# Final combine of the expert rows: three of eight slots load the second half into its own buffer and the vector engine adds it

A Trainium2 kernel in raw Bass, reviewed for correctness before it was run.

## The reference

~~~python
import numpy as np
import jax
import jax.numpy as jnp
def _softmax(x, axis=-1):
    return jax.nn.softmax(x, axis=axis)
def _gelu(x):
    return jax.nn.gelu(x, approximate=True)
def _silu(x):
    return jax.nn.silu(x)
def _sigmoid(x):
    return jax.nn.sigmoid(x)
def _layernorm(x, axis=-1, eps=1e-05):
    m = jnp.mean(x, axis=axis, keepdims=True)
    v = jnp.var(x, axis=axis, keepdims=True)
    return (x - m) / jnp.sqrt(v + eps)
def _scatter_add(tgt, idx, src, axis=0):
    return tgt.at[idx].add(src)
def _segment_sum(src, seg, n):
    return jax.ops.segment_sum(src, seg, n)
kernel_name = 'mk_adaln_d1_jaxref_r4_5d569c'
def setup_inputs(seed: int=0):
    np.random.seed(seed)
    _w = jnp.asarray
    def _L0_attn_setup():
        import jax, jax.numpy as jnp
        import numpy as np
        HEAD_DIM = 128
        HIDDEN_DIM = 256
        B, S = (4, 1024)
        key = jax.random.key(seed)
        k_x, k_q, k_k, k_v, k_o = jax.random.split(key, 5)
        scale = 1.0 / np.sqrt(HIDDEN_DIM)
        return {'x': jax.random.normal(k_x, (B, S, HIDDEN_DIM), dtype=jnp.float32), 'head_dim_mask': jnp.ones((HEAD_DIM,), dtype=jnp.int32), 'w_q': jax.random.normal(k_q, (HIDDEN_DIM, HEAD_DIM), dtype=jnp.float32) * scale, 'w_k': jax.random.normal(k_k, (HIDDEN_DIM, HEAD_DIM), dtype=jnp.float32) * scale, 'w_v': jax.random.normal(k_v, (HIDDEN_DIM, HEAD_DIM), dtype=jnp.float32) * scale, 'w_o': jax.random.normal(k_o, (HEAD_DIM, HIDDEN_DIM), dtype=jnp.float32) * (1.0 / np.sqrt(HEAD_DIM))}
    _L0_attn_in = _L0_attn_setup()
    def _L0_ffn_setup():
        import jax, jax.numpy as jnp
        import numpy as np
        B, S, H = (2, 512, 256)
        E_ROUTED = 8
        TOP_K = 2
        I = 512
        key = jax.random.key(seed)
        ks = jax.random.split(key, 9)
        s = 0.02
        return {'x': jax.random.normal(ks[0], (B, S, H), dtype=jnp.float32), 'shared_gate': jax.random.normal(ks[1], (I, H), dtype=jnp.float32) * s, 'shared_up': jax.random.normal(ks[2], (I, H), dtype=jnp.float32) * s, 'shared_down': jax.random.normal(ks[3], (H, I), dtype=jnp.float32) * s, 'gate_w': jax.random.normal(ks[4], (E_ROUTED, H, I), dtype=jnp.float32) * s, 'up_w': jax.random.normal(ks[5], (E_ROUTED, H, I), dtype=jnp.float32) * s, 'down_w': jax.random.normal(ks[6], (E_ROUTED, I, H), dtype=jnp.float32) * s, 'router_w': jax.random.normal(ks[7], (E_ROUTED, H), dtype=jnp.float32) * s, 'routing_bias': jnp.zeros((E_ROUTED,), dtype=jnp.float32)}
    _L0_ffn_in = _L0_ffn_setup()
    _L0_c = _w((lambda *s: np.random.randn(*s).astype(np.float32) * 0.05)(4, 256))
    _L0_wmod = _w((lambda *s: np.random.randn(*s).astype(np.float32) * 0.05)(256, 6 * 256) * 256 ** (-0.5))
    _d = {'L0_attn_x': _L0_attn_in['x'], 'L0_attn_head_dim_mask': _L0_attn_in['head_dim_mask'], 'L0_attn_w_q': _L0_attn_in['w_q'], 'L0_attn_w_k': _L0_attn_in['w_k'], 'L0_attn_w_v': _L0_attn_in['w_v'], 'L0_attn_w_o': _L0_attn_in['w_o'], 'L0_ffn_shared_gate': _L0_ffn_in['shared_gate'], 'L0_ffn_shared_up': _L0_ffn_in['shared_up'], 'L0_ffn_shared_down': _L0_ffn_in['shared_down'], 'L0_ffn_gate_w': _L0_ffn_in['gate_w'], 'L0_ffn_up_w': _L0_ffn_in['up_w'], 'L0_ffn_down_w': _L0_ffn_in['down_w'], 'L0_ffn_router_w': _L0_ffn_in['router_w'], 'L0_ffn_routing_bias': _L0_ffn_in['routing_bias'], 'L0_c': _L0_c, 'L0_wmod': _L0_wmod}
    _x0 = _d['L0_attn_x']
    _d['L0_attn_x'] = jax.random.normal(jax.random.fold_in(jax.random.key(seed), 1), (4, 2048, 256), dtype=_x0.dtype)
    del _x0
    return _d
def reference(L0_attn_x, L0_attn_head_dim_mask, L0_attn_w_q, L0_attn_w_k, L0_attn_w_v, L0_attn_w_o, L0_ffn_shared_gate, L0_ffn_shared_up, L0_ffn_shared_down, L0_ffn_gate_w, L0_ffn_up_w, L0_ffn_down_w, L0_ffn_router_w, L0_ffn_routing_bias, L0_c, L0_wmod):
    def _L0_attn_ref(x, head_dim_mask, w_q, w_k, w_v, w_o):
        import jax, jax.numpy as jnp
        import numpy as np
        HEAD_DIM = 128
        HIDDEN_DIM = 256
        B, S = (4, 1024)
        q = jnp.einsum('bsh,hd->bsd', x, w_q)
        k = jnp.einsum('bsh,hd->bsd', x, w_k)
        v = jnp.einsum('bsh,hd->bsd', x, w_v)
        scale = 1.0 / jnp.sqrt(jnp.asarray(HEAD_DIM, dtype=x.dtype))
        scores = jnp.einsum('bqd,bkd->bqk', q, k) * scale
        A = jax.nn.softmax(scores, axis=-1)
        h = jnp.einsum('bqk,bkd->bqd', A, v)
        h = h * head_dim_mask.astype(h.dtype)
        y = jnp.einsum('bsd,dh->bsh', h, w_o)
        return y
    def _L0_ffn_ref(x, shared_gate, shared_up, shared_down, gate_w, up_w, down_w, router_w, routing_bias):
        import jax, jax.numpy as jnp
        import numpy as np
        B, S, H = (2, 512, 256)
        E_ROUTED = 8
        TOP_K = 2
        I = 512
        b, s, h = x.shape
        shared = jnp.einsum('bsi,hi->bsh', jax.nn.silu(jnp.einsum('bsh,ih->bsi', x, shared_gate)) * jnp.einsum('bsh,ih->bsi', x, shared_up), shared_down)
        logits = jnp.einsum('bsh,eh->bse', x, router_w) + routing_bias
        probs = jax.nn.sigmoid(logits)
        scores, indices = jax.lax.top_k(probs, TOP_K)
        scores = scores / jnp.sum(scores, axis=-1, keepdims=True)
        t = b * s
        xf = x.reshape(t, h)
        idx = indices.reshape(t, TOP_K)
        sc = scores.reshape(t, TOP_K)
        w = jnp.zeros((t, E_ROUTED), dtype=x.dtype)
        w = w.at[jnp.arange(t)[:, None], idx].add(sc)
        g = jax.nn.silu(jnp.einsum('th,ehi->tei', xf, gate_w))
        u = jnp.einsum('th,ehi->tei', xf, up_w)
        combined = jnp.einsum('tei,eih,te->th', g * u, down_w, w)
        return shared + combined.reshape(b, s, h)
    x = L0_attn_x
    mod = (_silu(L0_c) @ L0_wmod).reshape(L0_c.shape[0], 6, 1, -1)
    sa, ca, ga, sb, cb, gb = (mod[:, 0], mod[:, 1], mod[:, 2], mod[:, 3], mod[:, 4], mod[:, 5])
    ga = (2 * (ga >= 0) - 1) * jnp.maximum(jnp.abs(ga), 0.25)
    gb = (2 * (gb >= 0) - 1) * jnp.maximum(jnp.abs(gb), 0.25)
    h = _layernorm(x, axis=-1) * (1 + ca) + sa
    x = x + ga * _L0_attn_ref(h, L0_attn_head_dim_mask, L0_attn_w_q, L0_attn_w_k, L0_attn_w_v, L0_attn_w_o)
    h = _layernorm(x, axis=-1) * (1 + cb) + sb
    x = x + gb * _L0_ffn_ref(h, L0_ffn_shared_gate, L0_ffn_shared_up, L0_ffn_shared_down, L0_ffn_gate_w, L0_ffn_up_w, L0_ffn_down_w, L0_ffn_router_w, L0_ffn_routing_bias)
    return x
_drawn_inputs = setup_inputs
def setup_inputs(seed=0):
    import zlib
    import numpy as np
    out = dict(_drawn_inputs(seed))
    spreads = {'L0_ffn_routing_bias': (0.0, 0.8)}
    factors = {'L0_attn_w_q': 3.309,
     'L0_attn_w_k': 3.311,
     'L0_attn_w_v': 3.154,
     'L0_attn_w_o': 3.13,
     'L0_ffn_shared_gate': 8.0,
     'L0_ffn_shared_up': 8.0,
     'L0_ffn_shared_down': 8.0,
     'L0_ffn_gate_w': 8.0,
     'L0_ffn_up_w': 8.0,
     'L0_ffn_down_w': 8.0,
     'L0_ffn_router_w': 8.0,
     'L0_c': 2.892,
     'L0_wmod': 2.89}
    for name, (base, spread) in spreads.items():
        noise = np.random.default_rng([zlib.crc32(name.encode()), seed]).standard_normal(out[name].shape)
        drawn = base * np.exp(spread * noise) if base else spread * noise
        out[name] = jnp.asarray(drawn.astype(out[name].dtype))
    for name, factor in factors.items():
        out[name] = (out[name] * factor).astype(out[name].dtype)
    return out
~~~

## The kernel before

This version passed the check below.

Parts that the change does not touch are left out, as marked.

~~~python
from contextlib import ExitStack
from itertools import chain
import numpy as np
import concourse.bass as bass
from concourse import mybir
F32 = mybir.dt.float32
F32R = mybir.dt.float32r
BF16 = mybir.dt.bfloat16
I32 = mybir.dt.int32
U32 = mybir.dt.uint32
ALU = mybir.AluOpType
ACT = mybir.ActivationFunctionType
AX_X = mybir.AxisListType.X
P = 128
EPS = 1e-5
FLOOR = 0.25
ds = bass.ds
def product(pe, out, l_hi, l_lo, r_hi, r_lo, first=True, last=True):
    pe.matmul(out, l_hi, r_hi, start=first, stop=False)
    pe.matmul(out, l_hi, r_lo, start=False, stop=False)
    return pe.matmul(out, l_lo, r_hi, start=False, stop=last)
def hold(eng, d, semaphore, value):
    eng.wait_ge(semaphore, value)
    eng.sem_inc(d.passed, 1)
def attention_phase(nc, d, x, cT_in, wmod, wqkv, wo, mask, router_w, router_bias):
    NB, S, H = x.shape
    D = P
    HC = H // P
    NT = S // P
    GQ = 256
    NG = S // GQ
    ALL = NB * NG
    SCALE = float(D) ** -0.5
    PAIR = 1024
    HALF = NT // 2
    RING = 3 * HALF
    QS = NG + 1
    with ExitStack() as ctx:
        sb = lambda n, s, t: ctx.enter_context(nc.sbuf_tensor(n, s, t))
        sem = lambda n: ctx.enter_context(nc.semaphore(n))
        s_pair = [ctx.enter_context(nc.psum_tensor(f"s_pair{i}", [P, PAIR], F32)) for i in range(2)]
        t_pair = ctx.enter_context(nc.psum_tensor("t_pair", [P, PAIR], F32))
        o_bank = ctx.enter_context(nc.psum_tensor("o_bank", [P, 512], F32))
        y_bank = ctx.enter_context(nc.psum_tensor("y_bank", [P, 512], F32))
        rows, ident = d.mod_rows, d.ident
        W = d.piece
        region = lambda n, s, t, o: nc.alloc_sbuf_tensor_at(n, s, t, offset=o)
        at = lambda k: d.z_at + 4 * S * k
        kT_hi, kT_lo = ([region(f"{n}{a}", [P, S], F32R, at(4 * a + k)) for a in range(2)]
                        for k, n in enumerate(("kT_hi", "kT_lo")))
        v_hi, v_lo = ([region(f"{n}{a}", [P, NT, D], F32R, at(4 * a + k + 2)) for a in range(2)]
                      for k, n in enumerate(("v_hi", "v_lo")))
        at = lambda k: d.w_shared_at + 4 * k
        XS = region("XS", [P, 3, 2, H], F32, at(0))
# ... lines 55 to 73 left out
        XR = sb("XR", [P, 3, 2, H], F32)
# ... lines 75 to 94 left out
        pT_lo = sb("pT_lo", [P, RING, GQ], F32R)
        early_hi = pT_hi[:, 0:NT, :].rearrange("p (m c) q -> p m c q", c=HC)
        early_lo = pT_lo[:, 0:NT, :].rearrange("p (m c) q -> p m c q", c=HC)
        assert nc.sbuf_base <= d.xT_at
        qT_hi = sb("qT_hi", [P, QS, GQ], F32R)
        qT_lo = sb("qT_lo", [P, QS, GQ], F32R)
        assert nc.sbuf_base >= d.xT_at + 48 * H
        PIECES = len(d.matrices)
# ... lines 103 to 122 left out
        x_v = x.rearrange("b (p t) h -> b p t h", p=P)
        x1_v = d.x1.rearrange("(b p t) h -> b p t h", p=P, t=NT)
        block = ctx.enter_context(nc.Block())
        has_m = lambda m: m < ALL
# ... lines 127 to 148 left out
        def ring(G, k):
            return (NT * G + k) % RING
        def two_tiles(ap):
            return ap.rearrange("p (t d) -> p t d", d=D)
# ... lines 153 to 414 left out
        def _(pe):
# ... lines 416 to 517 left out
            def values(G, h):
# ... lines 519 to 526 left out
                for k in range(HALF * h, HALF * h + HALF):
                    mm = product(pe, o_bank[:, 0:GQ], v_hi[b % 2][:, k, :], v_lo[b % 2][:, k, :],
                                 pT_hi[:, ring(G, k), :], pT_lo[:, ring(G, k), :], k == 0, k == NT - 1)
                if h == 1:
                    mm.then_inc(o_mm, 1)
# ... lines 532 to 761 left out
def inside(n, count):
    return not isinstance(n, int) or 0 <= n < count
def gated_blocks(ctx, nc, d, tag, count, H, I):
    HC, IC = H // P, I // P
    HALF_IC = IC // 2
    f = Namespace()
    sb = lambda n, s, t: ctx.enter_context(nc.sbuf_tensor(f"{tag}_{n}", s, t))
    sem = lambda n: ctx.enter_context(nc.semaphore(f"{tag}_{n}"))
    f.bank = [ctx.enter_context(nc.psum_tensor(f"{tag}_bank{i}", [P, 512], F32)) for i in range(8)]
# ... lines 771 to 793 left out
    def pe_turn_rows(pe, m, columns, rows, ready, value, free=None, taken=0):
        pe.wait_ge(ready, value)
        if free is not None:
            pe.wait_ge(free, taken)
        elif inside(m - 1, count):
# ... lines 799 to 879 left out
def both_halves(d, m, k):
    H = d.row - 4
# ... lines 882 to 897 left out
def turn_rows_of(pe, d, bank, m):
    HC = (d.row - 4) // P
# ... lines 900 to 912 left out
def join_statistics(dve, d, b):
    tb = slice(d.TB * b, d.TB * b + d.TB)
    mean = lambda k: d.stats1[:, tb, 3 * k + 1]
    second = lambda k: d.stats1[:, tb, 3 * k + 2]
    gap, both, squares = d.mean_gap[:, tb], d.mean_sum[:, tb], d.squares[:, tb]
    dve.tensor_tensor(gap, mean(0), mean(1), ALU.subtract).then_inc(d.moments, 1)
    dve.tensor_tensor(both, mean(0), mean(1), ALU.add).then_inc(d.moments, 1)
    dve.tensor_tensor(squares, second(0), second(1), ALU.add).then_inc(d.moments, 1)
    dve.wait_ge(d.moments, 5 * b + 3)
    dve.scalar_tensor_tensor(out=gap, in0=gap, scalar=(d.row - 4) / 4.0, in1=gap,
                             op0=ALU.mult, op1=ALU.mult).then_inc(d.moments, 1)
    dve.wait_ge(d.moments, 5 * b + 4)
    dve.tensor_tensor(squares, squares, gap, ALU.add).then_inc(d.moments, 1)
def deviations(pool, d, b):
    tb = slice(d.TB * b, d.TB * b + d.TB)
    pool.wait_ge(d.moments, 5 * b + 5)
    pool.tensor_scalar(d.mean_gap[:, tb], d.squares[:, tb], 1.0 / (d.row - 4), EPS, ALU.mult, ALU.add
                       ).then_inc(d.rstd_done, 1)
    pool.wait_ge(d.rstd_done, 2 * b + 1)
    pool.tensor_tensor(d.rstd[:, tb], d.mean_gap[:, tb], d.minus_half[:], ALU.pow).then_inc(d.rstd_done, 1)
def offsets(dve, d, first, last):
    tb = slice(d.TB * first, d.TB * last + d.TB)
    dve.wait_ge(d.rstd_done, 2 * last + 2)
    dve.scalar_tensor_tensor(out=d.offset[:, tb], in0=d.mean_sum[:, tb], scalar=-0.5, in1=d.rstd[:, tb],
                             op0=ALU.mult, op1=ALU.mult).then_inc(d.offset_done, 1)
def keep_busy(pe, d, out, n):
    for _ in range(n):
        pe.matmul(out[:, 0:4 * P].rearrange("p (k n) -> p k n", k=4), d.before[:],
                  d.ones[:].unsqueeze(1).to_broadcast([P, 4, P]), start=True, stop=True)
def columns_of(parts, lo_at, o, n):
    return lambda c: parts[:, o + n * c:o + n * c + n], lambda c: parts[:, lo_at + o + n * c:lo_at + o + n * c + n]
def ffn_phase(nc, d, out):
    E, I, W, ROW = d.E, d.I, d.piece, d.row
    H = ROW - 4
    HC, IC = H // P, I // P
    NB, NT, TB = d.NB, d.NT, d.TB
    T = P * NT
    STEPS = d.steps
    ALL = STEPS + d.extra
    B = d.blocks
    NP = d.pairs
    L0 = ALL + 2 * NP
    LATE = NT - ALL
    GROUPS = len(d.groups)
    GS = STEPS // GROUPS
    RING = d.ring
    C = 2
    CHUNKS = NT // C
    SLOTS = 8
    FIRST = 4
    chunk_order, chunks_of = [], []
    resting = iter(range((ALL + FIRST) // C))
    for i in range(LATE):
        chunks_of.append([])
        goal = len(chunk_order) + (0 if i < 4 else 1 if i % 2 and i > 9 else 2)
        if i >= FIRST + 4 and i % 2 == 0:
            chunks_of[i].append((ALL + i - 4) // C)
        while len(chunk_order) + len(chunks_of[i]) < goal:
            chunks_of[i].append(next(resting))
        first = len(chunk_order)
        chunk_order += chunks_of[i]
        chunks_of[i] = list(range(first, len(chunk_order)))
    assert len(chunk_order) == CHUNKS - 2
    chunk_order += [CHUNKS - 1, CHUNKS - 2]
    assert sorted(chunk_order) == list(range(CHUNKS))
    PIECE = I
    PIECES = 4 * W // PIECE
    Z, rows = d.Z, d.mod_rows
    with ExitStack() as ctx:
        sb = lambda n, s, t: ctx.enter_context(nc.sbuf_tensor(n, s, t))
        sem = lambda n: ctx.enter_context(nc.semaphore(n))
        f = gated_blocks(ctx, nc, d, "f", L0 + LATE, H, I)
        w_hi_done, w_lo_done = sem("w_hi_done"), sem("w_lo_done")
        x_bank, l_bank, r_bank = f.bank[3], f.bank[6], f.bank[7]
        rw_both, bias = d.rw_both, d.bias_col
        rw_hi = rw_both[:, :, 0:E]
        spare = d.spare
        SLOT = 2 * GS * ROW
        in_slot = lambda ap: ap.rearrange("p (s t h) -> p s t h", s=2, t=GS)
        of_two = lambda ap: ap.rearrange("p (a n) -> p a n", a=2)
        more, more_at = d.more, d.more_at
        h_rows = d.h_rows = [d.h_rows[0]] + [in_slot(part[:, o:o + SLOT])
                                             for part, o in ((spare, 4 * W), (more, 0), (more, SLOT))]
        early_norm, early_vt, early_gys = (of_two(spare[:, SLOT + 2 * H * k:SLOT + 2 * H * k + 2 * H]) for k in range(3))
        assert SLOT + 6 * H <= 4 * W
        gys = [early_gys, of_two(more[:, 0:2 * H])]
        f.fourth = [nc.alloc_sbuf_tensor_at(n, [P, I], F32R, offset=more_at + 4 * (2 * H + I * k))
                    for k, n in enumerate(("aT_hi3", "aT_lo3"))]
        o = 2 * H + 2 * I
        late_norm = of_two(more[:, o:o + 2 * H])
        assert o + 2 * H <= SLOT
        h = more[:, SLOT:SLOT + 4 * ROW].rearrange("p (s t h) -> p s t h", s=2, t=2)
        o = SLOT + 4 * ROW
        y, late_vt = (of_two(more[:, o + 2 * H * k:o + 2 * H * k + 2 * H]) for k in range(2))
        assert o + 4 * H <= 2 * SLOT
        rstd, offset = d.rstd, d.offset
        ride = sb("ride", [P, 2, 2, 4], F32)
        is_first = sb("is_first", [P, 2, 2], F32)
        score = sb("score", [P, 2, 2], F32)
        goes_to = sb("goes_to", [P, 2, 2], I32)
        slots = d.w_all[:, 0, 0:SLOTS * C * H].bitcast(F32).rearrange("p (r t h) -> p r t h", r=SLOTS, t=C)
        three = lambda n, t=F32: sb(n, [P, GS, 2, E], t)
        logits, probs = three("logits"), three("probs")
        logits_T = sb("logits_T", [2 * E, 4 * P], F32)
        same, coded, pick1, rest, pick2 = (three(n) for n in ("same", "coded", "pick1", "rest", "pick2"))
        chosen_bf = three("chosen_bf", BF16)
        slot = rest
        best1, code1, best2, code2, total, gap, place2 = (
            sb(n, [P, GS, 2], F32) for n in ("best1", "code1", "best2", "code2", "total", "gap", "place2"))
        base = sb("base", [P, GROUPS + 1, E], F32)
        place_i = sb("place_i", [P, 2, NT], I32)
        count = sb("count", [P, E], F32)
        nblocks = sb("nblocks", [P, E], F32)
        ends = sb("ends", [P, E], F32)
        starts = sb("starts", [P, E + 1], F32)
        moved = sb("moved", [P, E + 1], F32)
        jump = sb("jump", [P, E], F32)
        PLAN_GROUP = GROUPS - 4
        behind = h_rows[PLAN_GROUP % RING].rearrange("p s t h -> p (s t h)")[:, 0:B * E].rearrange(
            "p (m e) -> p m e", e=E)
        over = behind[:, 0:d.most, :].rearrange("p m e -> p (m e)").rearrange("p (e m) -> p e m", e=E)
        moved_by = sb("moved_by", [P, B], F32)
        PACKS = NP // 2 + 1
        expert_of = sb("expert_of", [1, B + 1], F32)
        packed = sb("packed", [1, PACKS], F32)
        free_i = sb("free_i", [1, E], I32)
        x_loaded, gate_loaded = d.x_loaded, sem("s_gate_loaded")
        router_split, offset_done = d.router_split, d.offset_done
        norm_done, scaled_done, rows_ready = d.norm_done, d.scaled_done, d.rows_ready
        single_done, vt_done = sem("single_done"), sem("f_vt_done")
        gy_done = sem("gy_done")
        logit_mm, logit_copied, logit_turned = sem("logit_mm"), sem("logit_copied"), sem("logit_turned")
        logit_done, prob_done = sem("logit_done"), sem("prob_done")
        route, rank_mm, placed = sem("route"), sem("rank_mm"), sem("placed")
        sent = [sem(f"sent{i}") for i in range(RING)]
        free_known, padded, plan = sem("free_known"), sem("padded"), sem("plan")
        h_in = [sem("h_in0"), sem("h_in1")]
        y_sent = [sem("y_sent0"), sem("y_sent1")]
        y_copied, ride_done, told = sem("y_copied"), sem("ride_done"), sem("told")
        y_in = [sem(f"y_in{i}") for i in range(SLOTS)]
        y_sum = [sem(f"y_sum{i}") for i in range(SLOTS)]
        gated_done, out_done, stored = sem("gated"), sem("out_done"), sem("stored")
        block = ctx.enter_context(nc.Block())
        CHOSEN = 12
        SCORED = CHOSEN + 6
        ROUTE = SCORED + 6
        PLAN = 20 + E - 1
        ONCE = 16 * 2 * 2 * GS
        LOG_E = E.bit_length() - 1
        shared_weights = [columns_of(d.w_shared, 3 * W, W * k, n) for k, n in enumerate((I, I, H))]
        y_v = d.y_rows[0:2 * T, :].rearrange("(k p t) h -> k p t h", k=2, p=P)
        half = lambda j, par: j // 2 if isinstance(j, int) else (j - par) // 2
        SPLIT_AT = STEPS + 6
        def at(j):
            return slice(j, j + 1) if isinstance(j, int) else ds(j, 1)
        def pairs(eng, step):
            for j in range(4):
                step(j, j % 2)
            with eng.Fori(2, NP // 2 - 1) as i:
                step(2 * i, 0)
                step(2 * i + 1, 1)
            for j in range(NP // 2 * 2 - 2, NP):
                step(j, j % 2)
        def experts(eng, j):
            at_pack = at(j // 2 if isinstance(j, int) else half(j, 0))
            packed = eng.value_load(d.table[0:1, 1, at_pack], min_val=0, max_val=E ** 4 - 1)
            return [(packed >> (LOG_E * k)) & (E - 1) for k in range(4)]
        def raw_half(e, n):
            parts = d.w_all[:, ds(e & 1, 1) if not isinstance(e, int) else slice(e, e + 1), 0:2 * W].bitcast(F32)
            return parts.rearrange("p o (a n) -> p (o a) n", n=I)[:, :, I // 2 * n:I // 2 * n + I // 2]
        def of_half(t, n):
            return t[:, :, I // 2 * n:I // 2 * n + I // 2]
        def place_of(j, par, n):
            return ALL + 2 * j + n, ALL + 2 * par + n
        def home(m):
            return m % 3 if m < ALL else (0, 3, 1, 2)[(m - ALL) % 4]
        def step_of(s):
            return STEPS + s if s < d.extra else L0 + s - d.extra
        def single_norm(s):
            return early_norm[:, s % 2, :] if s < d.extra else late_norm[:, s % 2, :]
        def single_vt(s):
            return early_vt[:, s % 2, :] if s < d.extra else late_vt[:, s % 2, :]
        def shared_count(m):
            return m + 1 if m < ALL else ALL + m - L0 + 1
# ... lines 1097 to 1099 left out
        def _(sp):
# ... lines 1101 to 1103 left out
                for k in range(HC):
                    src = d.mod_d.rearrange("o (b j c p) -> p (o j) c b", b=NB, j=4, c=HC)[:, j + 1, k, :]
                    sp.dma_start(d.mod_cols[:, j, k, :], src, allow_slow_non_contiguous=True).then_inc(gate_loaded, 16)
            for semaphore, value in d.x1_stored:
                sp.wait_ge(semaphore, value)
            for b in range(NB):
                if b not in d.first_half:
                    d.load_rows(sp, b)
            sp.wait_ge(d.s_const, d.n_tables)
            sp.dma_start(d.x_rows[d.spare_row:d.spare_row + 2 * P * E, :].rearrange("(e p) h -> p e h", p=P),
                         d.pad[:].unsqueeze(1).to_broadcast([P, 2 * E, ROW])).then_inc(padded, 16)
            def load_weights(e, k, n):
                o = n * k
                part, at_w = (o // W) % 2, o % W
                src = d.raw[e][part] if o < 2 * W else d.w_parts[(3 + e) // 3, :, part, W * ((3 + e) % 3):W * ((3 + e) % 3) + W]
                sp.dma_start(d.w_all[:, e % 2, o:o + n].bitcast(F32), src[:, at_w:at_w + n]).then_inc(d.w_ready, 16)
            for k in range(4):
                load_weights(0, k, W)
            sp.wait_ge(free_known, 1)
            for e in range(E):
                row = sp.value_load(free_i[0:1, e:e + 1], min_val=0, max_val=d.all_rows - 2 * P)
                sp.dma_start(d.x_rows[ds(row, 2 * P), :].rearrange("(e p) h -> p e h", p=P),
                             d.pad[:].unsqueeze(1).to_broadcast([P, 2, ROW])).then_inc(padded, 16)
            for b in range(NB):
                sp.wait_ge(x_loaded[b], 16)
            sp.wait_ge(gate_loaded, 80)
            sp.wait_ge(plan, PLAN)
            sp.wait_ge(f.xT_mm, ALL)
            sp.wait_ge(gy_done, ALL)
            sp.wait_ge(sent[0], ONCE * (GROUPS // RING))
            sp.wait_ge(d.w_ready, 64)
            for e in range(1, E):
                if e >= 2:
                    end = sp.value_load(d.ends_i[0:1, e - 2:e - 1], min_val=0, max_val=2 * NP)
                    hold(sp, d, f.y_mm, end + ALL)
                for k in range(PIECES):
                    load_weights(e, k, PIECE)
                    sp.wait_ge(d.w_ready, 16 * (PIECES * (e - 1) + k + 1) + 64)
            def load(k):
                n = C * chunk_order[k]
                sp.dma_start(slots[:, k % SLOTS], y_v[0, :, n:n + C, :]).then_inc(y_in[k % SLOTS], 16)
            sp.wait_ge(f.y_mm, L0)
            for t in range(2):
                sp.wait_ge(y_sent[t], 16 * NP)
            for k in range(SLOTS):
                load(k)
            for k in range(CHUNKS):
                if k == CHUNKS - 2:
                    continue
                sp.wait_ge(out_done, k + 1)
                n = C * chunk_order[k]
                sp.dma_start(out[n // TB, :, n % TB:n % TB + C, :], Z[:, d.home(n):d.home(n) + C, :]
                             ).then_inc(stored, 16)
                if k + SLOTS < CHUNKS:
                    load(k + SLOTS)
            n = C * chunk_order[CHUNKS - 2]
            for t in range(C):
                sp.wait_ge(gy_done, ALL + FIRST + t + 1)
                sp.dma_start(out[n // TB, :, n % TB + t, :], Z[:, d.home(n + t), :]).then_inc(stored, 16)
            sp.wait_ge(stored, 16 * (CHUNKS - 1 + C))
        @block.gpsimd
        def _(pool):
            d.set_tables(pool)
            deviations(pool, d, NB - 1)
            for g, (first, size) in enumerate(d.groups):
                pool.wait_ge(rows_ready, first + size)
                pool.wait_ge(placed, 2 * g + 2)
                for i in range(size):
                    for part in range(2):
                        n = STEPS * part + first + i
                        for k in range(2):
                            pool.indirect_dma_start(
                                d.x_rows, bass.IndirectOffsetOnAxis(ap=place_i[:, k, n:n + 1], axis=0),
                                h_rows[g % RING][:, part, i, :], None).then_inc(sent[g % RING], 16)
            pool.wait_ge(padded, 16 * (E + 1))
            pool.wait_ge(plan, PLAN)
            for i in range(RING):
                pool.wait_ge(sent[i], ONCE * (GROUPS // RING))
            def load(j, par):
                row = pool.value_load(d.table[0:1, 0, at(j)], min_val=0, max_val=d.all_rows - 2 * P)
                pool.dma_start(h[:, par, :, :], d.x_rows[ds(row, 2 * P), :].rearrange("(p t) h -> p t h", t=2)
                               ).then_inc(h_in[par], 16)
            def scatter(j, par):
                for t in range(2):
                    if t == 1 or inside(j - 1, NP):
                        hold(pool, d, y_sent[1 - t], 16 * j + 16 * t)
                    hold(pool, d, y_copied, 2 * j + t + 1)
                    pool.indirect_dma_start(d.y_rows, bass.IndirectOffsetOnAxis(ap=goes_to[:, par, t:t + 1], axis=0),
                                            y[:, t, :], None).then_inc(y_sent[t], 16)
            def step(j, par):
                if inside(j + 2, NP):
                    pool.wait_ge(ride_done, j + 1)
                    hold(pool, d, f.xT_mm, 2 * j + ALL + 2)
                    load(j + 2, par)
                if inside(j - 1, NP):
                    scatter(j - 1, 1 - par)
            load(0, 0)
            load(1, 1)
            pairs(pool, step)
            scatter(NP - 1, (NP - 1) % 2)
            for k in range(CHUNKS):
                n = C * chunk_order[k]
                pool.wait_ge(y_in[k % SLOTS], 16 * (k // SLOTS + 1))
                pool.dma_start(slots[:, k % SLOTS], y_v[1, :, n:n + C, :], accum_op=ALU.add
                               ).then_inc(y_sum[k % SLOTS], 16)
        @block.scalar
        def _(act):
            def normalise(m):
                if m % TB == 0:
                    act.wait_ge(offset_done, m // TB + 1)
                    for k in (m // TB, m // TB + NB // 2):
                        act.wait_ge(x_loaded[k], 16)
                g = m // GS
                if m % GS == 0 and g >= RING:
                    act.wait_ge(sent[g % RING], ONCE * (g // RING))
                normalise_rows(act, d, m)
            def normalise_single(s):
                if s >= 2:
                    act.wait_ge(f.xT_mm, step_of(s - 2) + 1)
                n = STEPS + s
                act.activation(single_norm(s), Z[:, d.home(n), :], ACT.Identity, scale=rstd[:, n:n + 1],
                               bias=offset[:, n:n + 1]).then_inc(single_done, 1)
            def single_high(s):
                m = step_of(s)
                b = (STEPS + s) // TB
                act.wait_ge(f.xT_mm, m + 1)
                if s == 0:
                    act.wait_ge(gate_loaded, 80)
                if s >= 2:
                    act.wait_ge(f.xT_lo_done, step_of(s - 2) + 1)
                for c in range(HC):
                    act.activation(single_vt(s)[:, P * c:P * c + P], x_bank[:, P * c:P * c + P], ACT.Identity,
                                   scale=d.mod_cols[:, 1, c, b:b + 1], bias=d.mod_cols[:, 0, c, b:b + 1]
                                   ).then_inc(vt_done, 1)
                act.wait_ge(vt_done, HC * s + HC)
                act.activation(f.pair_rows(f.xT_hi, m), single_vt(s).rearrange("p (c t) -> p c t", t=P),
                               ACT.Copy).then_inc(f.xT_hi_done, 1)
            def split_high(j, n, e):
                if isinstance(e, int):
                    act.wait_ge(sent[1], ONCE * (GROUPS // RING))
                    act.wait_ge(d.w_ready, 64)
                else:
                    act.wait_ge(f.up_mm, 2 * j + (ALL + n - 1))
# ... lines 1247 to 1281 left out
            def step(j, par):
# ... lines 1283 to 1302 left out
                if inside(j - 1, NP):
                    output(j - 1, 1 - par, 1)
                if not inside(j + 1, NP):
                    single_high(d.extra + 1)
                f.act_silu(act, m1)
# ... lines 1308 to 1322 left out
        def _(pe):
# ... lines 1324 to 1357 left out
            def turn(m):
# ... lines 1359 to 1362 left out
                else:
                    s = tile_of(m) - STEPS
                    after_single = s not in (0, d.extra)
                    f.pe_turn_rows(pe, m, HC, lambda c: single_norm(s)[:, P * c:P * c + P], single_done, s + 1,
                                   vt_done if after_single else None, HC * s)
# ... lines 1368 to 1370 left out
            def down_two(j, par, e):
                m, k = place_of(j, par, 0)
                columns = lambda o: lambda c: d.w_all[:, ds(e & 1, 1), o + H * c:o + H * c + H]
                pe.wait_ge(f.aT_lo_done, m + 2)
                for t in range(2):
# ... lines 1376 to 1447 left out
        def _(dve):
# ... lines 1449 to 1525 left out
            def routing(n):
                g, i = (n - GS + 1) // GS, (n - GS + 1) % GS
                if 0 <= g < GROUPS and not (g == GROUPS - 1 and i == 3):
                    (choose_first, choose_second, scores, place)[i](g)
                if g == GROUPS - 1 and i == 2:
# ... lines 1531 to 1557 left out
            def plan_experts():
                op(dve.tensor_reduce(expert_of[:, 1:], behind[0:1, :, 0:E - 1], AX_X, ALU.add))
                by_pair = expert_of[:].rearrange("o (i two) -> o i two", two=2)
                digit = [by_pair[:, 0:PACKS, 0], by_pair[:, 0:PACKS, 1],
                         by_pair[:, 1:PACKS + 1, 0], by_pair[:, 1:PACKS + 1, 1]]
                so_far = digit[3]
                for k in (2, 1, 0):
                    op(dve.scalar_tensor_tensor(out=packed[:], in0=so_far, scalar=float(E), in1=digit[k],
                                                op0=ALU.mult, op1=ALU.add))
                    so_far = packed[:]
                op(dve.tensor_copy(d.table[:, 1, 0:PACKS], packed[:]))
            def plan_moves():
                op(dve.tensor_tensor(behind, behind, jump[:].unsqueeze(1).to_broadcast([P, B, E]), ALU.mult))
            def plan_rows():
                op(dve.tensor_reduce(moved_by[:], behind, AX_X, ALU.add))
                op(dve.tensor_tensor(d.block_rows[:], c.own_rows[:],
                                     moved_by[:, 0:NP].unsqueeze(2).to_broadcast([P, NP, 2]), ALU.add))
                op(dve.tensor_copy(d.table[:, 0, 0:NP], d.block_rows[0:1, :, 0]))
                op(dve.tensor_tensor(d.ends_i[:], ends[0:1], ends[0:1], ALU.add))
                assert p[0] == PLAN, p[0]
            def rides(j, par):
                if inside(j - 2, NP):
                    dve.wait_ge(told, 4 * j - 4)
                dve.wait_ge(h_in[par], 16 * half(j, par) + 16)
                dve.tensor_copy(ride[:, par, :, :], h[:, par, :, H:H + 4]).then_inc(ride_done, 1)
            def tell(j, par):
                dve.wait_ge(ride_done, j + 1)
                if inside(j - 2, NP):
                    hold(dve, d, y_sent[1], 16 * j - 16)
                rows_of = d.block_rows[:, at(j), :].rearrange("p o t -> p (o t)")
                dve.tensor_tensor(is_first[:, par, :], ride[:, par, :, 1], rows_of, ALU.is_equal).then_inc(told, 1)
                dve.wait_ge(told, 4 * j + 1)
                dve.scalar_tensor_tensor(out=goes_to[:, par, :], in0=is_first[:, par, :], scalar=-float(T),
                                         in1=ride[:, par, :, 0], op0=ALU.mult, op1=ALU.add).then_inc(told, 1)
                dve.tensor_tensor(score[:, par, :], is_first[:, par, :], ride[:, par, :, 3], ALU.mult).then_inc(told, 1)
                dve.wait_ge(told, 4 * j + 3)
                dve.tensor_tensor(score[:, par, :], score[:, par, :], ride[:, par, :, 2], ALU.add).then_inc(told, 1)
            def split_low(j, n, e):
                dve.wait_ge(w_hi_done, 2 * j + n + 1)
                dve.tensor_tensor(of_half(d.w_cur_lo, n), raw_half(e, n), of_half(d.w_cur_hi, n).bitcast(F32),
                                  ALU.subtract).then_inc(w_lo_done, 1)
            def gate_chunk(k):
                dve.wait_ge(y_sum[k % SLOTS], 16 * (k // SLOTS + 1))
                c = chunk_order[k]
                if ALL + FIRST <= C * c < NT - C:
                    dve.wait_ge(f.y_out, shared_count(L0 + C * c + C - 1 - ALL))
                gate = rows[:, C * c // TB, 0:H].unsqueeze(1).to_broadcast([P, C, H])
                dve.tensor_tensor(slots[:, k % SLOTS], slots[:, k % SLOTS], gate, ALU.mult).then_inc(gated_done, 1)
            def output_chunk(k):
                n = C * chunk_order[k]
                own = Z[:, d.home(n):d.home(n) + C, :]
                dve.wait_ge(gy_done, min(ALL + FIRST, max(ALL, n + C)))
                dve.wait_ge(gated_done, k + 1)
                dve.tensor_tensor(own, own, slots[:, k % SLOTS], ALU.add).then_inc(out_done, 1)
            def add_late(i):
                k = chunk_order.index((ALL + i) // C)
                m = L0 + i
                dve.wait_ge(f.y_mm, m + 1)
                dve.wait_ge(y_sum[k % SLOTS], 16 * (k // SLOTS + 1))
                part = slots[:, k % SLOTS, (ALL + i) % C, :]
                dve.tensor_tensor(part, f.y_bank[m % 2][:, 0:H], part, ALU.add).then_inc(f.y_out, 1)
            dve.tensor_copy(base[:, 0, :], d.first_row[:, 0:E]).then_inc(d.base_set, 1)
            scale(2)
            shift(2)
            d.last_statistics()
            dve.wait_ge(d.stats1_done, NT)
            join_statistics(dve, d, NB - 1)
            for n in range(ALL):
                if n == 2:
                    offsets(dve, d, NB - 1, NB - 1)
                if n + 3 < STEPS:
                    scale(n + 3)
                if n >= 3:
                    gated(n - 3)
                if n + 3 < STEPS:
                    shift(n + 3)
                if n >= 3:
                    shared_out(n - 3)
                if n >= 1:
                    f.dve_pair_products_low(dve, n - 1, home(n - 1))
                if n + 2 < STEPS:
                    f.dve_both_low(dve, n + 2, n + 2)
                elif n + 2 < ALL:
                    single_low(n + 2 - STEPS)
                elif n + 1 == ALL:
                    rides(0, 0)
                    f.dve_two_low(dve, ALL, ALL // 2 % 2)
                routing(n)
                if n == STEPS + 1:
                    dve.tensor_copy(free_i[:], base[0:1, GROUPS, :]).then_inc(free_known, 1)
                f.dve_products(dve, n, f.up_home(n))
                if n in (SPLIT_AT, SPLIT_AT + 1):
                    split_low(0, n - SPLIT_AT, 0)
                if n < STEPS and n % 2 == 0:
                    add_logits(n)
                if n == STEPS + 2:
                    plan_counts()
                if n == STEPS + 3:
                    plan_ends()
                    plan_starts()
                if n == STEPS + 4:
# ... lines 1659 to 1694 left out
            for i in range(LATE):
                m = L0 + i
                if 3 <= i < 3 + FIRST:
                    gated(m - 3)
                    shared_out(m - 3)
# ... lines 1700 to 1708 left out
            last = L0 + LATE - 1
            gate_chunk(CHUNKS - 2)
            output_chunk(CHUNKS - 2)
            f.dve_pair_products_low(dve, last, home(last))
            add_late(LATE - 3)
            gate_chunk(CHUNKS - 1)
            output_chunk(CHUNKS - 1)
            for m in (last - 1, last):
                gated(m)
                dve.wait_ge(out_done, CHUNKS - 1)
                shared_out(m)
def constants(nc, d, sb, sem, E, NBLK):
# ... lines 1721 to 1747 left out
    def set_tables(pool):
        H = d.row - 4
# ... lines 1750 to 1753 left out
        pool.iota(c.own_rows[:], pattern=[[2 * P, d.pairs], [1, 2]], base=0, channel_multiplier=2,
                  allow_small_or_imprecise_dtypes=True).then_inc(d.s_const, 1)
        count(d.tokens[:], 1, d.NT, P * d.NT, d.NT)
        pool.memset(d.pad[:, 0:H], 0.0).then_inc(d.s_const, 1)
        count(d.pad[:, H:H + 1], 1, 1, 2 * P * d.NT, 1)
        pool.memset(d.pad[:, H + 1:H + 2], -1.0).then_inc(d.s_const, 1)
        pool.memset(d.pad[:, H + 2:H + 4], 0.0).then_inc(d.s_const, 1)
# ... lines 1761 to 1763 left out
def layer(nc, x, mask, cT_in, wmod, wqkv, wo, shared_gate, shared_up, shared_down, router_w, router_bias,
          gate_w, up_w, down_w, out):
    d = Namespace()
    NB, S, H = x.shape
    E = router_w.shape[2]
    T = NB * S
    TOP = 2
    d.NB, d.NT, d.E = NB, T // P, E
    d.capacity = T + 2 * P
    d.spare_row = E * d.capacity
# ... lines 1774 to 1777 left out
    I = shared_gate.shape[2]
# ... lines 1779 to 1787 left out
    d.x1 = nc.dram_tensor("x1", (T, H), F32, kind="Internal").ap()
    d.x_rows = nc.dram_tensor("x_rows", (d.all_rows, d.row), F32, kind="Internal").ap()
    d.mod_d = nc.dram_tensor("mod_d", (1, NB * 4 * H), F32, kind="Internal").ap()
    d.y_rows = nc.dram_tensor("y_rows", (TOP * T + P, H), F32, kind="Internal").ap()
    d.w_parts = nc.dram_tensor("w_parts", ((E + 5) // 3, P, 2, 3 * d.piece), F32, kind="Internal").ap()
# ... lines 1793 to 1796 left out
    with ExitStack() as ctx:
        sb = lambda n, s, t: ctx.enter_context(nc.sbuf_tensor(n, s, t))
        sem = lambda n: ctx.enter_context(nc.semaphore(n))
# ... lines 1800 to 1842 left out
        W = d.piece
        sb("w_block", [P, 12 * W], F32)
        at = nc.sbuf_base - 48 * W
        assert at == base
        d.w_all = nc.alloc_sbuf_tensor_at("w_all", [P, 2, 4 * W], F32R, offset=at)
        d.w_cur_hi, d.w_cur_lo = (nc.alloc_sbuf_tensor_at(n, [P, 2 * H // P, I], F32R, offset=at + 8 * W * k)
                                  for k, n in ((4, "w_cur_hi"), (5, "w_cur_lo")))
# ... lines 1850 to 1854 left out
        d.consts.own_rows = sb("own_rows", [P, d.pairs, 2], F32)
        d.tokens = sb("tokens", [P, d.NT], F32)
        d.pad = sb("pad", [P, d.row], F32)
        d.block_rows = sb("block_rows", [P, d.pairs, 2], F32)
# ... lines 1859 to 1862 left out
def kernel(**inputs):
# ... lines 1864 to 1867 left out
    H = a["wmod"].shape[0]
    E, _, I = a["ffn_gate_w"].shape
# ... lines 1870 to 1890 left out
    aps = [nc.dram_tensor(f"in_{k}", v.shape, mybir.dt.from_np(v.dtype), kind="ExternalInput").ap()
           for k, v in arrays.items()]
    out = nc.dram_tensor("out_0", a["attn_x"].shape, F32, kind="ExternalOutput").ap()
# ... lines 1894 to 1897 left out
~~~

## The change

At the end of the FFN phase each output chunk needs the sum of two gathered expert rows, which until now Pool formed with an accumulating DMA onto the first half. The change takes slots 0, 3 and 6 off that path: SP loads the second half straight into a parallel buffer in the other weight parity, `second`, and the vector engine adds it into `slots`. This shortens the load-then-accumulate chain for three chunks in eight and relieves the Pool queue. The add is placed before the first reader of the chunk, either the gate multiply or the late shared-expert addition.

~~~diff
--- before.py
+++ after.py
@@ -958,8 +958,9 @@
     RING = d.ring
     C = 2
     CHUNKS = NT // C
     SLOTS = 8
+    BESIDE = (0, 3, 6)
     FIRST = 4
     chunk_order, chunks_of = [], []
     resting = iter(range((ALL + FIRST) // C))
     for i in range(LATE):
@@ -1009,9 +1010,10 @@
         ride = sb("ride", [P, 2, 2, 4], F32)
         is_first = sb("is_first", [P, 2, 2], F32)
         score = sb("score", [P, 2, 2], F32)
         goes_to = sb("goes_to", [P, 2, 2], I32)
-        slots = d.w_all[:, 0, 0:SLOTS * C * H].bitcast(F32).rearrange("p (r t h) -> p r t h", r=SLOTS, t=C)
+        in_slots = lambda e: d.w_all[:, e, 0:SLOTS * C * H].bitcast(F32).rearrange("p (r t h) -> p r t h", r=SLOTS, t=C)
+        slots, second = in_slots(0), in_slots(1)
         three = lambda n, t=F32: sb(n, [P, GS, 2, E], t)
         logits, probs = three("logits"), three("probs")
         logits_T = sb("logits_T", [2 * E, 4 * P], F32)
         same, coded, pick1, rest, pick2 = (three(n) for n in ("same", "coded", "pick1", "rest", "pick2"))
@@ -1051,8 +1053,9 @@
         y_copied, ride_done, told = sem("y_copied"), sem("ride_done"), sem("told")
         y_in = [sem(f"y_in{i}") for i in range(SLOTS)]
         y_sum = [sem(f"y_sum{i}") for i in range(SLOTS)]
         gated_done, out_done, stored = sem("gated"), sem("out_done"), sem("stored")
+        second_added = sem("second_added")
         block = ctx.enter_context(nc.Block())
         CHOSEN = 12
         SCORED = CHOSEN + 6
         ROUTE = SCORED + 6
@@ -1141,8 +1144,10 @@
                     sp.wait_ge(d.w_ready, 16 * (PIECES * (e - 1) + k + 1) + 64)
             def load(k):
                 n = C * chunk_order[k]
                 sp.dma_start(slots[:, k % SLOTS], y_v[0, :, n:n + C, :]).then_inc(y_in[k % SLOTS], 16)
+                if k % SLOTS in BESIDE:
+                    sp.dma_start(second[:, k % SLOTS], y_v[1, :, n:n + C, :]).then_inc(y_sum[k % SLOTS], 16)
             sp.wait_ge(f.y_mm, L0)
             for t in range(2):
                 sp.wait_ge(y_sent[t], 16 * NP)
             for k in range(SLOTS):
@@ -1201,8 +1206,10 @@
             load(1, 1)
             pairs(pool, step)
             scatter(NP - 1, (NP - 1) % 2)
             for k in range(CHUNKS):
+                if k % SLOTS in BESIDE:
+                    continue
                 n = C * chunk_order[k]
                 pool.wait_ge(y_in[k % SLOTS], 16 * (k // SLOTS + 1))
                 pool.dma_start(slots[:, k % SLOTS], y_v[1, :, n:n + C, :], accum_op=ALU.add
                                ).then_inc(y_sum[k % SLOTS], 16)
@@ -1595,9 +1602,19 @@
             def split_low(j, n, e):
                 dve.wait_ge(w_hi_done, 2 * j + n + 1)
                 dve.tensor_tensor(of_half(d.w_cur_lo, n), raw_half(e, n), of_half(d.w_cur_hi, n).bitcast(F32),
                                   ALU.subtract).then_inc(w_lo_done, 1)
+            ADDED = [sum(j % SLOTS in BESIDE for j in range(k)) for k in range(CHUNKS + 1)]
+            def add_second(k):
+                if k % SLOTS in BESIDE:
+                    dve.wait_ge(y_in[k % SLOTS], 16 * (k // SLOTS + 1))
+                    dve.wait_ge(y_sum[k % SLOTS], 16 * (k // SLOTS + 1))
+                    dve.tensor_tensor(slots[:, k % SLOTS], slots[:, k % SLOTS], second[:, k % SLOTS],
+                                      ALU.add).then_inc(second_added, 1)
+                    dve.wait_ge(second_added, ADDED[k + 1])
             def gate_chunk(k):
+                if not ALL + FIRST <= C * chunk_order[k] < NT - C:
+                    add_second(k)
                 dve.wait_ge(y_sum[k % SLOTS], 16 * (k // SLOTS + 1))
                 c = chunk_order[k]
                 if ALL + FIRST <= C * c < NT - C:
                     dve.wait_ge(f.y_out, shared_count(L0 + C * c + C - 1 - ALL))
@@ -1613,8 +1630,10 @@
                 k = chunk_order.index((ALL + i) // C)
                 m = L0 + i
                 dve.wait_ge(f.y_mm, m + 1)
                 dve.wait_ge(y_sum[k % SLOTS], 16 * (k // SLOTS + 1))
+                if (ALL + i) % C == 0:
+                    add_second(k)
                 part = slots[:, k % SLOTS, (ALL + i) % C, :]
                 dve.tensor_tensor(part, f.y_bank[m % 2][:, 0:H], part, ALU.add).then_inc(f.y_out, 1)
             dve.tensor_copy(base[:, 0, :], d.first_row[:, 0:E]).then_inc(d.base_set, 1)
             scale(2)
~~~

## The check

The check is the build for the chip, then a run in the instruction-level simulator with its race detector on. The run must end, and the outputs must be finite and agree with the reference within bounds. The ways it can end:

A. it passes
B. a data race: two accesses to the same memory (SBUF, PSUM or DRAM) that nothing orders, a PSUM bank conflict among them
C. a semaphore race: a wait that different increments can meet, or an increment or clear that is not ordered with a wait and can change what the wait sees
D. deadlock or hang: instructions wait on each other for ever, whether the build finds the cycle, the simulator stops, or the run times out
E. NaN or inf turns up in an output or on the way
F. wrong values: finite, but they differ from the reference by more than the check allows
G. a read of memory that was never written or still holds another tile's data, or an access out of bounds
H. the build refuses the kernel: no space, an operand or instruction that the hardware rules do not allow, or a check of the builder such as low-precision accumulation
I. the chip stops the program with an error

## The review, before the run

**Sizes.** T = 8192, so NT = 64, CHUNKS = 32 and STEPS = 32. The assert `len(chunk_order) == CHUNKS - 2` needs 30 entries from the `goal` rule. That holds only for LATE = 22, so ALL = 42 and `resting` covers chunks 0..22.

**Memory of `second`.** W = 1024 and SLOTS\*C\*H = 4096 = 4W, so `second` is exactly `w_all[:, 1]`. Its last users are the final pair's `raw_half` readers and `down_two`.
- SP first passes `sp.wait_ge(f.y_mm, L0)`. PE orders the ACT and DVE splits before its matmuls through `w_hi_done` and `w_lo_done`.
- All weight loads into `w_all[:, 1]` are waited on piece by piece through `w_ready`.
- This looks safe, as far as the shown code goes.

**DRAM source.** `y_v[1]` is read after both `y_sent[t]` reach 16\*NP. Safe.

**Reuse of a slot.** `load(k + SLOTS)` follows `out_done >= k + 1`. That comes after the add, the gate and the output of chunk k. Safe for `slots` and `second` alike.

**`y_in` and `y_sum`.** Each BESIDE slot gets one SP increment of 16 per turn on each semaphore, and Pool skips the same k. Four turns match `16 * (k // SLOTS + 1)`, and one DMA is in flight per semaphore. Safe.

**Read after write on DVE.** The wait on `second_added` stands between the add and the next reader. Both inputs start at partition 0, and the numerics are the same fp32 sum.

**`second_added` counts.** This place deserves the least trust. `ADDED[k + 1]` is a count in order of k, so it is right only if DVE executes the adds in order of k. For late chunks the add is issued from `add_late`, ahead of that chunk's `gate_chunk`.

Positions per step are i=4: 0,1; i=5: 2,3; i=6: 4,5; i=7: 6,7; i=8: 8,9. Position 8 is chunk 23 (tiles 46 and 47, late indices 4 and 5) in slot 0, which is in BESIDE. Position 6 is in slot 6, also in BESIDE.

The loop body is partly left out, but its order can be pinned down:
- The tail calls `add_late(LATE - 3)`, and the visible head does `gated(m - 3)` and `shared_out(m - 3)` for i in 3..6. So the loop runs `add_late(i - 3)` from i = 7.
- `gate_chunk(8)` at i = 8 waits for `f.y_out` to count late tile 5, which `add_late(5)` of the same trip supplies. The earlier version passed, so `add_late` must precede the gates within a trip.

At i = 7, DVE therefore runs `add_late(4)` before `gate_chunk(6)`:
- `add_late(4)` finds k = 8. Since (42+4) % 2 == 0, it calls `add_second(8)`.
- The adds done so far are k = 0 and k = 3. This one raises `second_added` to 3.
- The next instruction is `dve.wait_ge(second_added, ADDED[9])`. ADDED[9] counts 0, 3, 6 and 8, which is 4.
- The missing increment is `add_second(6)`, which stands later in the same DVE stream. Only DVE increments this semaphore, so the wait can never be met.

SP then stays at `out_done >= 7` with six chunks output, and the kernel cannot end. Data for k = 8 is present by then, because `load(8)` needs only `out_done >= 1`.

The other late BESIDE positions are in order. k = 24 is added at i = 17, after 22. k = 27 is added at i = 19, after 24. k = 30 is added in the tail as the twelfth. Only the 6/8 pair is inverted.

The remaining doubt is whether the hidden lines place `add_late` unusually, for example in pairs on even trips. The lone `add_late(LATE - 3)` in the tail speaks against that.

**Chances:** A 11%, B 4%, C 2%, D 78%, E 1%, F 2%, G 1%, H 1%, I 0%.

Forecast: D

## The result

The version deadlocked.

~~~text
DeadlockException: Deadlock detected!
simulate(): machine quiescent with 9 timeline(s) still parked — deadlock:
  core 0 I-10173: parked on SemWait { wait: SyncWait { sync_type: semaphore, id: 217, ant_name: Some("y_in7"), wait_mode: sem_ge_imm, wait_value: Some(32), wait_reg: None }, receive_overhead_ns: 8 }
  core 0 I-11326: parked on SemWait { wait: SyncWait { sync_type: semaphore, id: 176, ant_name: Some("f_prod_done"), wait_mode: sem_ge_imm, wait_value: Some(192), wait_reg: None }, receive_overhead_ns: 8 }
  core 0 I-11328: parked on DeviceAcquire { device: Engine { engine: Activation, component: WAIT_STAGE }, role: OTHER, parts: DeviceParts { mask: 65535, mode: 0 } }
  core 0 I-15512: parked on SemWait { wait: SyncWait { sync_type: semaphore, id: 123, ant_name: Some("xT_lo_done"), wait_mode: sem_ge_imm, wait_value: Some(194), wait_reg: None }, receive_overhead_ns: 12 }
  core 0 I-17994: parked on SemWait { wait: SyncWait { sync_type: semaphore, id: 229, ant_name: Some("second_added"), wait_mode: sem_ge_imm, wait_value: Some(4), wait_reg: None }, receive_overhead_ns: 7 }
  core 0 I-17996: parked on DeviceAcquire { device: Engine { engine: DVE, component: WAIT_STAGE }, role: OTHER, parts: DeviceParts { mask: 65535, mode: 0 } }
  core 0 I-17998: parked on DeviceAcquire { device: Engine { engine: DVE, component: WAIT_STAGE }, role: OTHER, parts: DeviceParts { mask: 65535, mode: 0 } }
  core 0 I-18001: parked on DeviceAcquire { device: Engine { engine: DVE, component: WAIT_STAGE }, role: OTHER, parts: DeviceParts { mask: 65535, mode: 0 } }
  core 0 I-9333: parked on SemWait { wait: SyncWait { sync_type: semaphore, id: 227, ant_name: Some("out_done"), wait_mode: sem_ge_imm, wait_value: Some(7), wait_reg: None }, receive_overhead_ns: 0 }
  Core 0: DVE waits for an instruction of its own.
  The program has branches, so an instruction said to be still to come may never run.
  Core 0: DVE is stuck at I-17994 (TensorTensor, kernel.py:1637): second_added (Sem229) is 3 and must be >= 4. DVE I-18005 (TensorTensor, kernel.py:1611) would add 1, but comes 6 instructions after this wait, on the same engine; 8 more instructions would add to it.
  Core 0: PL is stuck at I-10173 (DMACopy, kernel.py:1214): y_in7 (Sem217) is 16 and must be >= 32. SP I-9338 (DMACopy, kernel.py:1147) would add 16, but comes 4 instructions after I-9333, where SP is stuck; 2 more instructions would add to it.
[cut]
~~~

## The repair

A later version passed the same check. Against the failing version:

~~~diff
--- before.py
+++ after.py
@@ -1597,26 +1597,27 @@
                 dve.scalar_tensor_tensor(out=goes_to[:, par, :], in0=is_first[:, par, :], scalar=-float(T),
                                          in1=ride[:, par, :, 0], op0=ALU.mult, op1=ALU.add).then_inc(told, 1)
                 dve.tensor_tensor(score[:, par, :], is_first[:, par, :], ride[:, par, :, 3], ALU.mult).then_inc(told, 1)
                 dve.wait_ge(told, 4 * j + 3)
                 dve.tensor_tensor(score[:, par, :], score[:, par, :], ride[:, par, :, 2], ALU.add).then_inc(told, 1)
             def split_low(j, n, e):
                 dve.wait_ge(w_hi_done, 2 * j + n + 1)
                 dve.tensor_tensor(of_half(d.w_cur_lo, n), raw_half(e, n), of_half(d.w_cur_hi, n).bitcast(F32),
                                   ALU.subtract).then_inc(w_lo_done, 1)
-            ADDED = [sum(j % SLOTS in BESIDE for j in range(k)) for k in range(CHUNKS + 1)]
+            added = [0]
             def add_second(k):
                 if k % SLOTS in BESIDE:
                     dve.wait_ge(y_in[k % SLOTS], 16 * (k // SLOTS + 1))
                     dve.wait_ge(y_sum[k % SLOTS], 16 * (k // SLOTS + 1))
                     dve.tensor_tensor(slots[:, k % SLOTS], slots[:, k % SLOTS], second[:, k % SLOTS],
                                       ALU.add).then_inc(second_added, 1)
-                    dve.wait_ge(second_added, ADDED[k + 1])
+                    added[0] += 1
+                    dve.wait_ge(second_added, added[0])
             def gate_chunk(k):
                 if not ALL + FIRST <= C * chunk_order[k] < NT - C:
                     add_second(k)
                 dve.wait_ge(y_sum[k % SLOTS], 16 * (k // SLOTS + 1))
                 c = chunk_order[k]
                 if ALL + FIRST <= C * c < NT - C:
                     dve.wait_ge(f.y_out, shared_count(L0 + C * c + C - 1 - ALL))
                 gate = rows[:, C * c // TB, 0:H].unsqueeze(1).to_broadcast([P, C, H])
                 dve.tensor_tensor(slots[:, k % SLOTS], slots[:, k % SLOTS], gate, ALU.mult).then_inc(gated_done, 1)
~~~

## Why

**The fault.** `second_added` is one shared counter, and its wait value is a count by chunk position: `ADDED = [sum(j % SLOTS in BESIDE for j in range(k)) for k in range(CHUNKS + 1)]`. `add_second(k)` increments the counter once and then runs `dve.wait_ge(second_added, ADDED[k + 1])`. That value is right only if DVE issues the adds in rising order of k.

The change itself breaks that order. `gate_chunk` adds for ordinary chunks. For late chunks, `if (ALL + i) % C == 0:` in `add_late` does it, ahead of that chunk's own gate.

**Which add waits.** With NT = 64, the assert on `len(chunk_order)` gives LATE = 22 and so ALL = 42. The `goal` rule puts chunk 23 (tiles 46 and 47) at position 8, slot 0, which is in `BESIDE`. `add_late(4)` has (42 + 4) % 2 == 0, so it calls `add_second(8)`. ADDED[9] counts positions 0, 3, 6 and 8, which is 4. No other position in `BESIDE` waits for 4.

**The tool's message.** DVE is stuck at I-17994, kernel.py:1637, which is the `dve.tensor_tensor(part, ...)` of `add_late`. It carries the wait for `second_added` >= 4, and the count is 3.

SP is parked on `out_done` >= 7, so positions 0 to 5 have been output and their adds, 0 and 3, are done. With the add for position 8 that makes 3. The missing one is position 6.

In code order the waiter, in `add_late(4)`, stands first. The add it needs, I-18005 at kernel.py:1611, comes 6 instructions later on the same engine. DVE waits for its own later instruction.

The totals agree. Twelve positions of 32 fall in `BESIDE`, 3 adds are done, and the tool lists I-18005 plus "8 more instructions".

**Who waits behind DVE.** SP cannot pass the wait for position 6, so it never issues `load(15)`. Pool waits for that load: slot 7, second turn, `y_in7` >= 32.

**The other side of the same error.** Had `add_second(6)` been reached, its wait would be ADDED[7] = 3. The adds for 0, 3 and 8 already make 3, so the wait could pass before its own add had finished. Not run.

**The repair.** `added = [0]` with `added[0] += 1` takes the number at the moment the add is emitted, and `dve.wait_ge(second_added, added[0])` waits for exactly that add. All calls of `add_second` come from unrolled Python, so emission order is the order of the DVE stream.

Position 8 now waits for 3 and position 6 for 4. This cures the fault: the wait still stands between the add and the next reader, and it now covers the right increment. Every changed line of the repair belongs to it, the deletion of `ADDED` included. The buffers, the loads and the places of the adds are unchanged.

**Not settled.** The body of the `range(LATE)` loop is partly left out, so the trip in which `add_late(4)` runs is inferred. The message fixes that it comes after the output of position 5 and before the add for position 6, but not the trip. The waits on `f_prod_done` and `xT_lo_done` are not traced here; the repaired version passed, so no separate hang stood behind them.

## On a chip

It would hang on a chip too, though no run on one is shown. The Trainium skill ("PSUM — Partial Sum Buffer") says VectorE's queue is strict FIFO, and by the code only the vector engine increments `second_added`, so the later add can never overtake the wait. The Trainium skill ("Debugging Trainium Hangs") names unsatisfiable semaphore waits as a cause of hangs.

## The review in hindsight

The review was right in letter and cause. The step that decided it was to treat `ADDED[k + 1]` as a count that holds only "if DVE executes the adds in order of k", and then to list the positions in the order in which `add_late` and `gate_chunk` reach them.

"The missing increment is `add_second(6)`, which stands later in the same DVE stream" agrees with what the tool reported, with the same numbers: 3 against 4. The tool names the line of the add and not its position; position 6 follows from SP's wait. SP parked on `out_done` >= 7 was also foretold.

It inferred the placement of `add_late` from the visible head and tail of the loop, and said so. It did not mention the second half of the miscount: ADDED[7] = 3 would let the wait of position 6 pass early. That did not affect the forecast.

## What to carry to other kernels

When a wait on a shared counter takes its value from an index, list the increments in the order in which the engine issues them and compare that order with the index. Look hardest where a change gives the same helper two call sites, one of which runs ahead of the other. Where the waiting engine is the only one that increments the counter, a value too high by one can be met only by a later instruction of the same in-order stream, so the wait never ends. In unrolled code, a count kept where the increment is emitted follows the order of emission, which is the stream's order when one engine makes all the increments; check whether another engine also increments the counter.
